# A change to a kernel

A Trainium2 kernel in Tile for eight cores. Each change is traced through the code before it is run; then its result is given, and at the end why.

## The inputs

From the reference program:

~~~python
kernel_name = 'mk_recurrent_d1_jaxref_r2_96d178'
~~~

The reference program's inputs, by name, type and shape, before any split over the cores:

~~~text
L0_attn_x: bfloat16 [8, 1024, 512]
L0_attn_local_qkv_w: bfloat16 [512, 384]
L0_attn_sparse_qkv_w: bfloat16 [512, 384]
L0_attn_memory_bank: bfloat16 [64, 128]
L0_attn_memory_proj_w: bfloat16 [512, 128]
L0_attn_mem_out_w: bfloat16 [256, 128]
L0_attn_mem_out_b: bfloat16 [128]
L0_attn_pred_in_w: bfloat16 [512, 128]
L0_attn_pred_in_b: bfloat16 [128]
L0_attn_pred1_w: bfloat16 [128, 256]
L0_attn_pred1_b: bfloat16 [256]
L0_attn_pred2_w: bfloat16 [256, 128]
L0_attn_pred2_b: bfloat16 [128]
L0_attn_warboss_w: bfloat16 [512, 512]
L0_attn_warboss_b: bfloat16 [512]
L0_ffn_w1: bfloat16 [512, 2048]
L0_ffn_b1: bfloat16 [2048]
L0_ffn_w2: bfloat16 [2048, 512]
L0_ffn_b2: bfloat16 [512]
~~~

## The kernel

This version passes the check below.

~~~python
import concourse.tile as tile
from concourse import libnrt, mybir
from concourse.masks import make_identity
BF = mybir.dt.bfloat16
F32 = mybir.dt.float32
I32 = mybir.dt.int32
ALU = mybir.AluOpType
ACTF = mybir.ActivationFunctionType
AX = mybir.AxisListType
T = 1024
D = 512
H = 128
NT = T // 128
SCALE = float(H) ** -0.5
KTOP = 102
NCNT = 5
GROUPS = ((0, 5),), ((5, 3),)
NA = 5
def input_shard_spec():
    return {"L0_attn_x": (("core_a", "core_b", "hbm"), None, None)}
def kernel(tc, ins, outs):
    nc = tc.nc
    out = outs[0]
    I = {k[3:]: v for k, v in ins.items()}
    x = I["attn_x"]
    import contextlib
    es = contextlib.ExitStack()
    with es:
        cst = es.enter_context(tc.tile_pool(name="cst", bufs=1))
        wk = es.enter_context(tc.tile_pool(name="wk", bufs=2))
        ps = es.enter_context(tc.psum_pool(name="ps", bufs=2))
        dr = es.enter_context(tc.tile_pool(name="dr", bufs=1, space=_dram()))
        def ct(shape, dt=BF, name=None):
            return cst.tile(shape, dt, name=name, tag=name)
        xt = [ct([128, D], BF, f"x{i}") for i in range(NT)]
        for i in range(NT):
            (nc.sync if i % 2 == 0 else nc.scalar).dma_start(out=xt[i][:], in_=x[0, i * 128:(i + 1) * 128, :])
        def load(shape, name, src, eng=nc.sync):
            t = ct(shape, BF, name)
            eng.dma_start(out=t[:], in_=src)
            return t
        def chunks(w):
            return w.rearrange("(c p) n -> p c n", p=128)
        wqkv_s = load([128, 4, 384], "wqkvs", chunks(I["attn_sparse_qkv_w"]))
        wpi = load([128, 4, 128], "wpi", chunks(I["attn_pred_in_w"]))
        bsm = ct([128, 5], BF, "bsm")
        for j, k in enumerate(["attn_pred_in_b", "attn_mem_out_b", "attn_pred2_b"]):
            nc.sync.dma_start(out=bsm[:, j:j + 1], in_=I[k].rearrange("(p c) -> p c", c=1))
        nc.sync.dma_start(out=bsm[:, 3:5], in_=I["attn_pred1_b"].rearrange("(c p) -> p c", p=128))
        wp1 = load([128, 256], "wp1", I["attn_pred1_w"][:, :])
        wqkv_l = load([128, 4, 384], "wqkvl", chunks(I["attn_local_qkv_w"]))
        b1 = load([128, 16], "b1", I["ffn_b1"].rearrange("(c p) -> p c", p=128))
        w1 = [load([128, 4, 512], f"w1_{j}", chunks(I["ffn_w1"][:, j * 512:(j + 1) * 512])) for j in range(4)]
        wmem = load([128, 4, 128], "wmem", chunks(I["attn_memory_proj_w"]))
        mb = load([64, 128], "mb", I["attn_memory_bank"][:, :])
        mo = load([128, 2, 128], "mo", chunks(I["attn_mem_out_w"]))
        wp2 = load([128, 2, 128], "wp2", chunks(I["attn_pred2_w"]))
        w2 = [load([128, 4, 512], f"w2_{j}", chunks(I["ffn_w2"][j * 512:(j + 1) * 512, :])) for j in range(4)]
        wb = load([128, 4, 512], "wb", chunks(I["attn_warboss_w"]))
        b2r = load([128, 512], "b2r", I["ffn_b2"][:].partition_broadcast(128))
        wbr = load([1, 512], "wbr", I["attn_warboss_b"].rearrange("(p n) -> p n", p=1))
        ident = ct([128, 128], BF, "ident")
        make_identity(nc, ident[:])
        ones1 = ct([128, 1], BF, "ones1")
        nc.gpsimd.memset(ones1[:], 1.0)
        onesr = ct([1, 128], BF, "onesr")
        nc.gpsimd.memset(onesr[:], 1.0)
        halfc = ct([128, 8], F32, "halfc")
        nc.gpsimd.memset(halfc[:], 0.5)
        nhalf = ct([128, 8], F32, "nhalf")
        nc.gpsimd.memset(nhalf[:], -0.5)
        mone = ct([128, 8], F32, "mone")
        nc.gpsimd.memset(mone[:], -1.0)
        iota8 = ct([128, 8], F32, "iota8")
        for j in range(8):
            nc.gpsimd.memset(iota8[:, j:j + 1], float(j))
        warm = ct([128, 512], BF, "warm")
        nc.vector.memset(warm[:], 0.0)
        def warm_up(n, src, tag="S"):
            p = ps.tile([128, T if tag == "S" else 512], F32, name=tag, tag=tag)
            for _ in range(n):
                nc.tensor.matmul(p[:, 0:512], src[:, 0:128], src[:, 0:512], start=True, stop=True)
        warm_up(11, warm)
        xnT = ct([128, 4, T], BF, "xnT")
        def layernorm(i):
            st = wk.tile([128, 6], F32, name="st")
            mv = wk.tile([128, 2], F32, name="mv")
            nc.vector.bn_stats(out=st[:], in_=xt[i][:])
            nc.vector.bn_aggr(out=mv[:], in_=st[:])
            rs = wk.tile([128, 2], F32, name="rs")
            nc.gpsimd.tensor_scalar(rs[:, 1:2], mv[:, 1:2], 1e-5, None, ALU.add)
            nc.gpsimd.tensor_tensor(out=rs[:, 0:1], in0=rs[:, 1:2], in1=nhalf[:, 0:1], op=ALU.pow)
            xn = wk.tile([128, D], BF, name="xn")
            nc.vector.tensor_scalar(xn[:], xt[i][:], mv[:, 0:1], rs[:, 0:1], ALU.subtract, ALU.mult)
            tp = ps.tile([128, NT, 128], BF, name="at", tag="at")
            for c in range(4):
                nc.tensor.transpose(tp[:, c, :], xn[:, c * 128:(c + 1) * 128], ident[:])
            nc.scalar.copy(out=xnT[:, :, i * 128:(i + 1) * 128], in_=tp[:, 0:4, :])
            if i < 4:
                warm_up(2, xn)
        def proj_half(dst, w_ap, n, evac):
            p = ps.tile([128, 512], F32, name="mm", tag="mm")
            for c in range(4):
                nc.tensor.matmul(p[:], w_ap(c), xnT[:, c, n * 512:(n + 1) * 512], start=c == 0, stop=c == 3)
            evac(dst[:, n * 512:(n + 1) * 512], p[:])
        qs, ks = ct([128, T], BF, "qs"), ct([128, T], BF, "ks")
        ql, kl = ct([128, T], BF, "ql"), ct([128, T], BF, "kl")
        h1 = ct([128, T], BF, "h1")
        h2 = ct([128, 2, T], BF, "h2")
        xp = ct([128, T], BF, "xp")
        kn = ct([128, NT, 132], BF, "kn")
        combT = ct([128, 4, T], BF, "combT")
        nc.gpsimd.memset(kn[:, :, 128:129], 1.0)
        def vscale(o, i):
            nc.vector.tensor_scalar(o, i, SCALE, None, ALU.mult)
        def vcopy(o, i):
            nc.vector.tensor_copy(out=o, in_=i)
        def hidden(n, evac):
            proj_half(h1, lambda c: wpi[:, c, :], n, evac)
        v = ct([128, NT, 256], BF, "v")
        def values(i, copy):
            p = ps.tile([128, 512], F32, name="mm", tag="mm")
            for k in range(2):
                for h, w in enumerate((wqkv_l, wqkv_s)):
                    for c in range(4):
                        nc.tensor.matmul(p[:, k * 256 + h * 128:k * 256 + (h + 1) * 128], xnT[:, c, (i + k) * 128:(i + k + 1) * 128],
                                         w[:, c, 256:384], start=c == 0, stop=c == 3)
            copy(out=v[:, i:i + 2, :], in_=p[:].rearrange("p (k f) -> p k f", k=2))
        for n in range(2):
            for i in range(n * 4, n * 4 + 4):
                layernorm(i)
            if n:
                hidden(0, lambda o, i: nc.scalar.activation(out=o, in_=i, func=ACTF.Identity, bias=bsm[:, 0:1], scale=1.0))
                values(0, nc.scalar.copy)
                values(2, nc.scalar.copy)
            proj_half(ks, lambda c: wqkv_s[:, c, 128:256], n, lambda o, i: nc.scalar.copy(out=o, in_=i))
            proj_half(qs, lambda c: wqkv_s[:, c, 0:128], n, vscale)
            tp = ps.tile([128, NT, 128], BF, name="at", tag="at")
            for j in range(4):
                nc.tensor.transpose(tp[:, j, :], ks[:, (n * 4 + j) * 128:(n * 4 + j + 1) * 128], ident[:])
            nc.scalar.copy(out=kn[:, n * 4:n * 4 + 4, 0:128], in_=tp[:, 0:4, :])
        pc = ps.tile([128, 512], F32, name="mm", tag="mm")
        for i in range(NT):
            nc.tensor.matmul(pc[:, 0:129], kn[:, i, 0:128], kn[:, i, 0:129], start=i == 0, stop=i == NT - 1)
        C = ct([128, 132], BF, "C")
        nc.vector.tensor_scalar(C[:, 0:129], pc[:, 0:129], 1.0 / T, None, ALU.mult)
        cq = ct([128, T], BF, "cq")
        for n in range(2):
            p = ps.tile([128, 512], F32, name="mm", tag="mm")
            sl = slice(n * 512, (n + 1) * 512)
            nc.tensor.matmul(p[:], C[:, 0:128], qs[:, sl], start=True, stop=True)
            nc.vector.tensor_tensor(out=cq[:, sl], in0=p[:], in1=qs[:, sl], op=ALU.mult)
        pm = ps.tile([128, 512], F32, name="mm", tag="mm")
        for i in range(NT):
            sl = slice(i * 128, (i + 1) * 128)
            nc.tensor.matmul(pm[:, i:i + 1], cq[:, sl], ones1[:], start=True, stop=True)
            nc.tensor.matmul(pm[:, 8 + i:9 + i], qs[:, sl], C[:, 128:129], start=True, stop=True)
        mom = ct([128, 16], F32, "mom")
        nc.vector.tensor_copy(out=mom[:], in_=pm[:, 0:16])
        sd = ct([128, 8], F32, "sd")
        t0 = ct([128, 8], F32, "t0")
        nc.gpsimd.tensor_tensor(out=sd[:], in0=mom[:, 8:16], in1=mom[:, 8:16], op=ALU.mult)
        nc.gpsimd.tensor_tensor(out=sd[:], in0=mom[:, 0:8], in1=sd[:], op=ALU.subtract)
        nc.gpsimd.tensor_scalar(sd[:], sd[:], 1e-12, None, ALU.max)
        nc.gpsimd.tensor_tensor(out=sd[:], in0=sd[:], in1=halfc[:], op=ALU.pow)
        nc.gpsimd.tensor_scalar(t0[:], sd[:], 1.2816, None, ALU.mult)
        nc.gpsimd.tensor_tensor(out=t0[:], in0=t0[:], in1=mom[:, 8:16], op=ALU.add)
        negm = ct([128, NT], F32, "negm")
        Pt = [ct([128, T], F32, f"P{i}") for i in range(NT)]
        kth, pick, fix = (ct([128, NT], F32, n) for n in ("kth", "pick", "fix"))
        nc.gpsimd.memset(fix[:], 0.0)
        fb = ct([128, T], F32, "fb")
        fb8 = ct([128, 8], F32, "fb8")
        den = ct([128, 2 * NT], F32, "den")
        def scores(q, k, i):
            s = ps.tile([128, T], F32, name="S", tag="S")
            for n in range(2):
                nc.tensor.matmul(s[:, n * 512:(n + 1) * 512], q[:, i * 128:(i + 1) * 128], k[:, n * 512:(n + 1) * 512], start=True, stop=True)
            return s
        junk_a = ct([128, T], BF, "junk_a")
        gp = nc.gpsimd
        class Search:
            def __init__(self, i0, G, miss):
                self.i0, self.G, self.miss = i0, G, miss
                self.s = {}
                self.cols = slice(i0, i0 + G)
                self.X = ct([128, 3, G], F32, f"X{i0}")
                self.B = ct([128, 2, 2, G], F32, f"B{i0}")
                self.M = ct([128, 3, 1, G], F32, f"M{i0}")
                self.W = ct([128, 2, 2, G], F32, f"W{i0}")
                self.V = ct([128, 4, G], F32, f"V{i0}")
                self.best = ct([128, 2, G], F32, f"best{i0}")
                self.tau = ct([128, G], F32, f"tau{i0}")
                self.g9 = ct([128, G], F32, f"g9{i0}")
                self.idx = ct([128, G], I32, f"idx{i0}")
                self.ridx = ct([128, G], F32, f"ridx{i0}")
                self.fidx = ct([128, G], F32, f"fidx{i0}")
            def scores(self, j):
                i = self.i0 + j
                self.s[j] = scores(qs, ks, i)
                nc.vector.tensor_reduce(out=negm[:, i:i + 1], in_=self.s[j][:], axis=AX.X, op=ALU.max, negate=True)
            def weights(self, j):
                i = self.i0 + j
                nc.scalar.activation(out=Pt[i][:], in_=self.s[j][:], func=ACTF.Exp, bias=negm[:, i:i + 1], scale=1.0)
            def init(self):
                gp.tensor_scalar(self.g9[:], sd[:, self.cols], 9.0 / 360.0, None, ALU.mult)
                gp.tensor_tensor(out=self.X[:, 0, :], in0=t0[:, self.cols], in1=negm[:, self.cols], op=ALU.add)
            def step(self, it, between={}):
                G, X, B, M, W, V = self.G, self.X, self.B, self.M, self.W, self.V
                nc.scalar.activation(out=X[:, 2, :], in_=X[:, 0, :], func=ACTF.Exp)
                for j in range(G):
                    nc.scalar.activation(out=junk_a[:], in_=Pt[self.i0 + j][:], func=ACTF.Sign, scale=-1.0,
                                         bias=X[:, 2, j:j + 1], accum_out=X[:, 1, j:j + 1])
                    for f in between.get(self.i0 + j, ()):
                        f()
                if it == 0:
                    gp.tensor_scalar(V[:, 0, :], X[:, 1, :], -829.0, None, ALU.add)
                    gp.tensor_tensor(out=V[:, 0, :], in0=V[:, 0, :], in1=self.g9[:], op=ALU.mult)
                    for side in range(2):
                        gp.tensor_tensor(out=B[:, side, 0, :], in0=X[:, 0, :], in1=V[:, 0, :], op=ALU.subtract)
                        gp.tensor_scalar(B[:, side, 1, :], X[:, 1, :], -8.0, 9 * 829.0, ALU.mult, ALU.add)
                gp.tensor_scalar(M[:, 1, 0, :], X[:, 1, :], 829.0, None, ALU.is_lt)
                gp.tensor_scalar(M[:, 0:3:2, 0, :], X[:, 1:2, :].to_broadcast([128, 2, G]), 829.0, None, ALU.is_ge)
                gp.tensor_tensor(out=W[:], in0=X[:, 0:2, :].unsqueeze(1).to_broadcast([128, 2, 2, G]), in1=M[:, 1:3, :, :].to_broadcast([128, 2, 2, G]), op=ALU.mult)
                gp.tensor_tensor(out=B[:], in0=B[:], in1=M[:, 0:2, :, :].to_broadcast([128, 2, 2, G]), op=ALU.mult)
                gp.tensor_tensor(out=B[:], in0=B[:], in1=W[:], op=ALU.add)
                if it < NCNT - 1:
                    gp.tensor_tensor(out=W[:, 0, :, :], in0=B[:, 1, :, :], in1=B[:, 0, :, :], op=ALU.subtract)
                    gp.tensor_scalar(V[:, 0, :], W[:, 0, 1, :], 1.0, None, ALU.max)
                    gp.tensor_tensor(out=V[:, 0, :], in0=V[:, 0, :], in1=mone[:, 0:G], op=ALU.pow)
                    gp.tensor_scalar(V[:, 1, :], B[:, 0, 1, :], -1.0, 829.0, ALU.mult, ALU.add)
                    gp.tensor_tensor(out=V[:, 1, :], in0=V[:, 1, :], in1=W[:, 0, 0, :], op=ALU.mult)
                    gp.tensor_tensor(out=V[:, 3, :], in0=V[:, 1, :], in1=V[:, 0, :], op=ALU.mult)
                    gp.tensor_tensor(out=X[:, 0, :], in0=B[:, 0, 0, :], in1=V[:, 3, :], op=ALU.add)
                    return
                gp.tensor_scalar(M[:, 0, 0, :], B[:, 0, 1, :], 821.5, None, ALU.is_ge)
                gp.tensor_scalar(M[:, 1, 0, :], B[:, 0, 1, :], 821.5, None, ALU.is_lt)
                gp.tensor_tensor(out=B[:], in0=B[:], in1=M[:, 0:2, :, :].to_broadcast([128, 2, 2, G]), op=ALU.mult)
                gp.tensor_tensor(out=self.best[:], in0=B[:, 0, :, :], in1=B[:, 1, :, :], op=ALU.add)
                gp.tensor_scalar(self.ridx[:], self.best[:, 1, :], 0.5, -411.25, ALU.mult, ALU.add)
                gp.tensor_copy(out=self.idx[:], in_=self.ridx[:])
                gp.tensor_copy(out=self.fidx[:], in_=self.idx[:])
                gp.tensor_scalar(V[:, 0, :], self.best[:, 1, :], 821.5, None, ALU.is_lt)
                gp.tensor_scalar(V[:, 1, :], self.best[:, 1, :], 836.5, None, ALU.is_gt)
                gp.tensor_tensor(out=self.miss, in0=V[:, 0, :], in1=V[:, 1, :], op=ALU.add)
            def taus(self):
                nc.scalar.activation(out=self.tau[:], in_=self.best[:, 0, :], func=ACTF.Exp)
            def finish(self, j):
                i = self.i0 + j
                mk = wk.tile([128, T], F32, name="mk", tag="mk", bufs=1)
                nc.vector.scalar_tensor_tensor(out=mk[:], in0=Pt[i][:], scalar=self.tau[:, j:j + 1], in1=Pt[i][:], op0=ALU.is_lt, op1=ALU.mult)
                m8 = wk.tile([128, 16], F32, name="m8")
                nc.vector.max(out=m8[:, 0:8], in_=mk[:])
                nc.vector.scalar_tensor_tensor(out=m8[:, 8:16], in0=iota8[:], scalar=self.fidx[:, j:j + 1], in1=m8[:, 0:8], op0=ALU.is_equal, op1=ALU.mult, accum_out=pick[:, i:i + 1])
            def settle(self, j):
                i = self.i0 + j
                nc.vector.tensor_tensor(out=kth[:, i:i + 1], in0=pick[:, i:i + 1], in1=fix[:, i:i + 1], op=ALU.max)
        dense = []
        def fill(n):
            for _ in range(min(n, len(dense))):
                dense.pop(0)()
        for n in range(2):
            dense.append(lambda n=n: proj_half(kl, lambda c: wqkv_l[:, c, 128:256], n, vcopy))
            dense.append(lambda n=n: proj_half(ql, lambda c: wqkv_l[:, c, 0:128], n, vscale))
        for i in range(4, NT, 2):
            dense.append(lambda i=i: values(i, nc.vector.tensor_copy))
        def prediction_out(n):
            sl = slice(n * 512, (n + 1) * 512)
            p = ps.tile([128, 512], F32, name="mm", tag="mm")
            for c in range(2):
                nc.tensor.matmul(p[:], wp2[:, c, :], h2[:, c, sl], start=c == 0, stop=c == 1)
            nc.vector.tensor_scalar(combT[:, 3, sl], p[:], bsm[:, 2:3], None, ALU.add)
        hT = ct([128, 16, T], BF, "hT")
        def ffn1(n, wc):
            sl = slice(n * 512, (n + 1) * 512)
            p = ps.tile([128, 512], F32, name="mm", tag="mm")
            for c in range(4):
                nc.tensor.matmul(p[:], w1[wc // 4][:, c, (wc % 4) * 128:(wc % 4 + 1) * 128], xnT[:, c, sl], start=c == 0, stop=c == 3)
            nc.vector.tensor_scalar(hT[:, wc, sl], p[:], b1[:, wc:wc + 1], 0.0, ALU.add, ALU.max)
        for n in range(2):
            for wc in range(16):
                dense.append(lambda n=n, wc=wc: ffn1(n, wc))
        mbT = ct([128, 64], BF, "mbT")
        mbo = ct([64, 128], BF, "mbo")
        mse = ct([128, NT, 64], F32, "mse")
        msm = ct([128, NT], F32, "msm")
        mss = ct([128, NT], F32, "mss")
        msb = ct([128, NT, 64], BF, "msb")
        mwT = ct([64, NT, 128], BF, "mwT")
        def memory_in():
            for n in range(2):
                proj_half(xp, lambda c: wmem[:, c, :], n, vcopy)
            tp = ps.tile([128, NT, 128], BF, name="at", tag="at")
            nc.tensor.transpose(tp[:, 0, 0:64], mb[:], ident[0:64, 0:64])
            vcopy(mbT[:], tp[:, 0, 0:64])
        def memory_scores():
            p = ps.tile([128, 512], F32, name="at", tag="at")
            nc.tensor.matmul(p[0:64, 0:128], mbT[:], mo[:, 1, :], start=True, stop=True)
            vcopy(mbo[:], p[0:64, 0:128])
            p = ps.tile([128, 512], F32, name="at", tag="at")
            for i in range(NT):
                nc.tensor.matmul(p[:, i * 64:(i + 1) * 64], xp[:, i * 128:(i + 1) * 128], mbT[:], start=True, stop=True)
            pv = p[:].rearrange("p (i m) -> p i m", m=64)
            nc.vector.tensor_reduce(out=msm[:], in_=pv, axis=AX.X, op=ALU.max)
            nc.vector.tensor_tensor(out=mse[:], in0=pv, in1=msm[:].unsqueeze(2).to_broadcast([128, NT, 64]), op=ALU.subtract)
        def memory_exp():
            nc.scalar.activation(out=mse[:], in_=mse[:], func=ACTF.Exp)
        def memory_out():
            nc.vector.tensor_reduce(out=mss[:], in_=mse[:], axis=AX.X, op=ALU.add)
            nc.vector.reciprocal(out=mss[:], in_=mss[:])
            nc.vector.tensor_tensor(out=msb[:], in0=mse[:], in1=mss[:].unsqueeze(2).to_broadcast([128, NT, 64]), op=ALU.mult)
            tp = ps.tile([128, NT, 128], BF, name="at", tag="at")
            for i in range(NT):
                nc.tensor.transpose(tp[0:64, i, :], msb[:, i, :], ident[:])
            vcopy(mwT[:], tp[0:64, :, :])
        def memory_done():
            for n in range(2):
                sl = slice(n * 512, (n + 1) * 512)
                p = ps.tile([128, 512], F32, name="mm", tag="mm")
                nc.tensor.matmul(p[:], mo[:, 0, :], xp[:, sl], start=True, stop=False)
                nc.tensor.matmul(p[:], mbo[:], mwT[:, n * 4:(n + 1) * 4, :], start=False, stop=True)
                nc.vector.tensor_scalar(combT[:, 2, sl], p[:], bsm[:, 1:2], None, ALU.add)
        rden = ct([128, 2 * NT], F32, "rden")
        nml = ct([128, NT], F32, "nml")
        class Attend:
            def __init__(self, head, i):
                self.head, self.i, self.col = head, i, head * NT + i
            def scores(self):
                i = self.i
                if self.head == 0:
                    self.s = scores(ql, kl, i)
                    nc.vector.tensor_reduce(out=nml[:, i:i + 1], in_=self.s[:], axis=AX.X, op=ALU.max, negate=True)
            def weights(self):
                i, c = self.i, self.col
                self.pb = wk.tile([128, T], BF, name="pb")
                if self.head == 0:
                    nc.scalar.activation(out=self.pb[:], in_=self.s[:], func=ACTF.Exp, bias=nml[:, i:i + 1], scale=1.0, accum_out=den[:, c:c + 1])
                else:
                    nc.vector.scalar_tensor_tensor(out=self.pb[:], in0=Pt[i][:], scalar=kth[:, i:i + 1], in1=Pt[i][:], op0=ALU.is_ge, op1=ALU.mult,
                                                   accum_out=den[:, c:c + 1])
            def norm(self):
                c = self.col
                nc.vector.reciprocal(out=rden[:, c:c + 1], in_=den[:, c:c + 1])
            def turn(self):
                self.tp = ps.tile([128, NT, 128], BF, name="at", tag="at")
                for j in range(NT):
                    nc.tensor.transpose(self.tp[:, j, :], self.pb[:, j * 128:(j + 1) * 128], ident[:])
            def copy(self):
                self.pT = wk.tile([128, NT, 128], BF, name="pT")
                nc.scalar.copy(out=self.pT[:], in_=self.tp[:])
            def product(self):
                h = self.head
                self.o = ps.tile([128, 512], F32, name="at", tag="at")
                for j in range(NT):
                    nc.tensor.matmul(self.o[:, 0:128], self.pT[:, j, :], v[:, j, h * 128:(h + 1) * 128], start=j == 0, stop=j == NT - 1)
            def scaled(self):
                self.on = wk.tile([128, 128], BF, name="on")
                nc.scalar.activation(out=self.on[:], in_=self.o[:, 0:128], func=ACTF.Copy, scale=rden[:, self.col:self.col + 1])
        def done(heads, tag="at"):
            tp2 = ps.tile([128, NT, 128], BF, name=tag, tag=tag)
            for j, a in enumerate(heads):
                nc.tensor.transpose(tp2[:, j, :], a.on[:], ident[:])
            for j, a in enumerate(heads):
                vcopy(combT[:, a.head, a.i * 128:(a.i + 1) * 128], tp2[:, j, :])
        class Out:
            def __init__(self, i):
                self.i = i
            def ffn2(self, q):
                i = self.i
                if q == 0:
                    self.pz = ps.tile([128, 512], F32, name="mm", tag="mm")
                for wc in range(4 * q, 4 * q + 4):
                    nc.tensor.matmul(self.pz[:], hT[:, wc, i * 128:(i + 1) * 128], w2[wc // 4][:, wc % 4, :], start=wc == 0, stop=wc == 15)
            def biased(self):
                self.z = wk.tile([128, 512], F32, name="z", bufs=3)
                nc.vector.tensor_tensor(out=self.z[:], in0=self.pz[:], in1=b2r[:], op=ALU.add)
            def gate_act(self):
                self.th = wk.tile([128, 512], F32, name="th", bufs=1)
                nc.scalar.activation(out=self.th[:], in_=self.z[:], func=ACTF.Tanh, scale=0.5)
            def gate(self):
                self.gg = wk.tile([128, 512], BF, name="gg", bufs=3)
                nc.vector.scalar_tensor_tensor(out=self.gg[:], in0=self.th[:], scalar=1.0, in1=self.z[:], op0=ALU.add, op1=ALU.mult)
            def mix(self):
                i = self.i
                self.pso = ps.tile([128, T], F32, name="S", tag="S")[:, 0:512]
                nc.tensor.matmul(self.pso, onesr[:], wbr[:], start=True, stop=False)
                for c in (2, 3, 0):
                    nc.tensor.matmul(self.pso, combT[:, c, i * 128:(i + 1) * 128], wb[:, c, :], start=False, stop=False)
            def mix_sparse(self):
                i = self.i
                nc.tensor.matmul(self.pso, combT[:, 1, i * 128:(i + 1) * 128], wb[:, 1, :], start=False, stop=True)
            def final(self):
                i = self.i
                so = wk.tile([128, 512], F32, name="so")
                nc.vector.scalar_tensor_tensor(out=so[:], in0=self.pso, scalar=0.5, in1=self.gg[:], op0=ALU.mult, op1=ALU.mult)
                (nc.vector if i == NT - 1 else nc.gpsimd).tensor_tensor(out=xt[i][:], in0=so[:], in1=xt[i][:], op=ALU.add)
        L = [Attend(0, i) for i in range(NT)]
        P = [Attend(1, i) for i in range(NT)]
        O = [Out(i) for i in range(NT)]
        AHEAD = 2
        for i in range(NT):
            for q in range(3):
                dense.append(lambda i=i, q=q: O[i].ffn2(q))
            dense.append(lambda i=i: (O[i].ffn2(3), O[i].biased()))
        class Phase:
            def __init__(self, groups):
                self.i0, self.G = groups[0][0], sum(g[1] for g in groups)
                self.last = self.i0 + self.G - 1
                self.miss = ct([128, self.G], BF, f"miss{self.i0}")
                self.count = ct([1, 1], I32, f"count{self.i0}")
                self.flags = ct([1, 128 * self.G], BF, f"flags{self.i0}")
                self.parts = [Search(i, g, self.miss[:, i - self.i0:i - self.i0 + g]) for i, g in groups]
            def part(self, i):
                s = [s for s in self.parts if s.i0 <= i < s.i0 + s.G][0]
                return s, i - s.i0
            def scores(self, i):
                s, j = self.part(i)
                s.scores(j)
            def weights(self, i):
                s, j = self.part(i)
                s.weights(j)
            def finish(self, i):
                s, j = self.part(i)
                s.finish(j)
            def settle(self, i):
                s, j = self.part(i)
                s.settle(j)
            def init(self):
                for s in self.parts:
                    s.init()
            def taus(self):
                for s in self.parts:
                    s.taus()
            def step(self, it, between):
                for s in self.parts:
                    s.step(it, between)
            def tally(self):
                nc.scalar.dma_start(out=self.flags[:].rearrange("o (p g) -> o p g", g=self.G), in_=self.miss[:])
            def rescue(self):
                G = self.G
                nc.vector.tensor_reduce(out=self.count[:], in_=self.flags[:], axis=AX.X, op=ALU.max)
                rv = nc.values_load(self.count[0:1, 0:1], engines=(mybir.EngineType.DVE,), min_val=0, max_val=128)
                with tc.If(rv > 0):
                    for i in range(self.i0, self.i0 + G):
                        src = Pt[i]
                        for r in range((KTOP - 1) // 8):
                            nc.vector.max(out=fb8[:], in_=src[:])
                            nc.vector.match_replace(out=fb[:], in_to_replace=fb8[:], in_values=src[:], imm_value=-1.0)
                            src = fb
                        nc.vector.max(out=fb8[:], in_=src[:])
                        nc.vector.tensor_copy(out=fix[:, i:i + 1], in_=fb8[:, (KTOP - 1) % 8:(KTOP - 1) % 8 + 1])
        NB = NT - NA
        S0, S1 = (Phase(g) for g in GROUPS)
        def finish(i):
            (S0 if i < NA else S1).finish(i)
        def settle(i):
            (S0 if i < NA else S1).settle(i)
        def prediction_in():
            for n in range(2):
                sl = slice(n * 512, (n + 1) * 512)
                for c in range(2):
                    p = ps.tile([128, 512], F32, name="at", tag="at")
                    nc.tensor.matmul(p[:], wp1[:, c * 128:(c + 1) * 128], h1[:, sl], start=True, stop=True)
                    nc.scalar.activation(out=h2[:, c, sl], in_=p[:], func=ACTF.Gelu, bias=bsm[:, 3 + c:4 + c], scale=1.0)
                fill(1)
        recv = [dr.tile([8, 128, D], BF, name=f"recv{i}", tag=f"recv{i}") for i in range(NT)]
        cc = es.enter_context(tc.collective(replica_groups=[list(range(8))], shared_outs=[r[:] for r in recv], sems=NT))
        def gather(tiles):
            for arm in tc.SwitchCoreId([mybir.EngineType.Pool, mybir.EngineType.SP]):
                rank = arm.logical % 8
                base = arm.logical - rank
                def phys(r):
                    return libnrt.logical_to_physical_core_id(base + r, arm.node_id_4)
                root = phys(0)
                if rank == 0:
                    if tiles[0] == 0:
                        cc.wait_entry_barrier(synchronizes=[r[:] for r in recv])
                    inc = sum(bin(libnrt.get_dma_mask_from_physical(phys(r), root)).count("1") for r in range(1, 8))
                    for i in tiles:
                        rows = slice(i * 128, (i + 1) * 128)
                        nc.sync.dma_start(out=out[0, rows, :], in_=xt[i][:])
                        cc.wait_inc(cc.sems[i], inc, acquire=[recv[i][:]])
                        nc.sync.dma_start(out=out[1:8, rows, :], in_=recv[i][1:8])
                else:
                    pa = libnrt.PhysicalAddress.from_phys(root, node_id=arm.node_id_4)
                    for i in tiles:
                        cc.remote_dma(recv[i][rank], xt[i][:], remote_sem=cc.sems[i], pid=pa.pnc, routing_id=pa.rid,
                                      dma_engine_mask=libnrt.get_dma_mask_from_physical(arm.pa.phys, root))
        ACT, PE, DVE = mybir.EngineType.Activation, mybir.EngineType.PE, mybir.EngineType.DVE
        with tc.manual_schedule(engines={ACT}):
            for i in range(NA):
                S0.scores(i)
                S0.weights(i)
            S0.init()
            hidden(1, lambda o, i: nc.vector.tensor_scalar(o, i, bsm[:, 0:1], None, ALU.add))
            fill(14)
            for k in range(5):
                if k < NB:
                    S1.scores(NA + k)
                if k:
                    L[k - 1].scores()
                if k == 3:
                    memory_in()
                    memory_scores()
                between = {}
                if k >= 3:
                    between[1] = [L[k - 3].scaled, lambda k=k: done([L[k - 3]])]
                    if k == 4:
                        between[2] = [memory_exp]
                S0.step(k, between)
                if k == 0:
                    prediction_in()
                if k >= 2:
                    L[k - 2].copy()
                    L[k - 2].product()
                if k < NB:
                    S1.weights(NA + k)
                if k == NB - 1:
                    S1.init()
                if k:
                    L[k - 1].weights()
                    if k < 4:
                        L[k - 1].norm()
                        L[k - 1].turn()
                if k == 2:
                    prediction_out(0)
                    prediction_out(1)
                if k == 4:
                    memory_out()
                    memory_done()
                fill(6)
            fill(len(dense) - 4 * (NT - AHEAD))
        def local(i, stage):
            if 0 <= i < NT:
                getattr(L[i], stage)()
        def sparse(i, stage):
            if 0 <= i < NT:
                getattr(P[i], stage)()
        def output(i, stage, *a):
            if 0 <= i < NT:
                getattr(O[i], stage)(*a)
        with tc.manual_schedule(engines={ACT, PE, DVE}):
            for s in range(NT + 2):
                if s == 0:
                    S0.taus()
                    S0.tally()
                    L[2].scaled()
                if s == NA:
                    S1.taus()
                    S1.tally()
                heads = [h[i] for h, i in ((P, s - 2), (L, s + 2)) if 0 <= i < NT]
                if s < 4:
                    L[4 + s].scores()
                output(s - 2, "mix")
                if heads:
                    done(heads, "mm")
                local(3 + s, "norm")
                if s < 5:
                    S1.step(s, {})
                sparse(s - 1, "turn")
                local(3 + s, "turn")
                if s < NT:
                    finish(s)
                    if s == 0:
                        S0.rescue()
                    if s == NA:
                        S1.rescue()
                    settle(s)
                output(s - 2, "mix_sparse")
                output(s - 2, "final")
                pieces = (3, 4, 3, 3, 3, 3, 3, 2, 0, 0)[s]
                fill(1 if pieces else 0)
                if s >= NT:
                    warm_up(5 if s == NT else 2, warm, "mm")
                sparse(s - 1, "copy")
                local(3 + s, "copy")
                fill(1 if pieces > 3 else 0)
                sparse(s, "weights")
                sparse(s, "norm")
                sparse(s - 1, "product")
                if s < 4:
                    L[4 + s].weights()
                output(s - 1, "gate_act")
                sparse(s - 1, "scaled")
                fill(1 if pieces else 0)
                local(3 + s, "product")
                local(3 + s, "scaled")
                output(s - 1, "gate")
                fill(1 if pieces > 2 else 0)
                if s >= 2:
                    gather([s - 2])
def _dram():
    import concourse.bass as bass
    return bass.MemoryType.DRAM
~~~

## The check

Each version is built for the chip and then run in the instruction-level simulator with its race detector on. The run must end, and the outputs must be finite and agree with the reference within bounds. A version can fail by a data race, a semaphore race, a deadlock, NaN or inf, wrong values, a read of memory that it has not written, or a refusal by the build. The simulator fills memory that was never written with NaN and refuses most reads of bytes that still belong to an earlier tile. Tile gives a tile its slot at its first write; tiles of one tag take their slots in the order in which the code first writes them, while other ready work may be reordered; a deadlock over slots is found when the kernel is built. The race detector takes semaphore waits and drains, with what follows from them, as order. Queue order serves between TensorE's matmuls and transposes, except in the row-tile case below; on another engine it does not order a compute instruction's write after an earlier compute instruction's read, whatever the distance. It also counts as data races, when nothing orders them, two engines on one PSUM bank and 32-partition quadrant, reads included; two matmuls from different row tiles of one tiling mode into one bank and quadrant; and two Pool instructions in which different Q7 cores both read or both write the same 16 partitions, the cores being counted from each operand's start partition. A wait on an engine's compute instruction covers its earlier compute instructions. Most reads of SBUF or PSUM bytes last written under another tensor's name are refused, padding included.

## Change 1, to the kernel above

~~~diff
--- before.py
+++ after.py
@@ -397,7 +397,7 @@
         L = [Attend(0, i) for i in range(NT)]
         P = [Attend(1, i) for i in range(NT)]
         O = [Out(i) for i in range(NT)]
-        AHEAD = 2
+        AHEAD = 1
         for i in range(NT):
             for q in range(3):
                 dense.append(lambda i=i, q=q: O[i].ffn2(q))
@@ -528,7 +528,7 @@
                 if k == 4:
                     memory_out()
                     memory_done()
-                fill(6)
+                fill(5)
             fill(len(dense) - 4 * (NT - AHEAD))
         def local(i, stage):
             if 0 <= i < NT:
@@ -568,13 +568,12 @@
                     settle(s)
                 output(s - 2, "mix_sparse")
                 output(s - 2, "final")
-                pieces = (3, 4, 3, 3, 3, 3, 3, 2, 0, 0)[s]
-                fill(1 if pieces else 0)
+                n = ((3, 0, 3), (2, 1, 1), (1, 1, 2), (1, 1, 1), (1, 1, 1), (1, 1, 1), (1, 1, 1), (1, 1, 0), (0, 0, 0), (0, 0, 0))[s]
+                fill(n[0])
                 if s >= NT:
                     warm_up(5 if s == NT else 2, warm, "mm")
                 sparse(s - 1, "copy")
                 local(3 + s, "copy")
-                fill(1 if pieces > 3 else 0)
                 sparse(s, "weights")
                 sparse(s, "norm")
                 sparse(s - 1, "product")
@@ -582,11 +581,11 @@
                     L[4 + s].weights()
                 output(s - 1, "gate_act")
                 sparse(s - 1, "scaled")
-                fill(1 if pieces else 0)
+                fill(n[1])
                 local(3 + s, "product")
                 local(3 + s, "scaled")
                 output(s - 1, "gate")
-                fill(1 if pieces > 2 else 0)
+                fill(n[2])
                 if s >= 2:
                     gather([s - 2])
 def _dram():
~~~

### Trace

1. Hunks in order.
- `AHEAD = 2` becomes 1: changes only `fill(len(dense) - 4 * (NT - AHEAD))`.
- `fill(6)` becomes `fill(5)` in the five-trip `k` loop: moves PE and DVE work that uses tag "mm", `hT` and `z`.
- `pieces` is replaced by a ten-entry tuple `n`, and the first fill becomes `fill(n[0])`: same tags.
- The fill after `local(3 + s, "copy")` is removed.
- The fill after `sparse(s - 1, "scaled")` becomes `fill(n[1])`.
- The last fill becomes `fill(n[2])`, ahead of `gather`. No tile, shape or semaphore is added.

2. Length of `dense`. Four entries for `kl`/`ql`, two from `for i in range(4, NT, 2)`, 32 for `ffn1`, and 8 x 4 = 32 for `ffn2`. The total is 70, and the first 38 come before `O[0].ffn2(0)`. Before the change: 14 + 2 (the two `fill(1)` in `prediction_in`) + 5 x 6 = 46 popped, 24 left, and the tail is `fill(0)`. After it: 14 + 2 + 25 = 41, 29 left, and the tail is `fill(29 - 28)`, one entry. So 42 are popped, and the 42nd is `O[0].ffn2(3), O[0].biased()`.

3. Is every remaining entry popped? The tuple sums per step are 6, 4, 4, 3, 3, 3, 3, 2, 0, 0, which add to 28. Exactly 28 remain. The tuple has ten entries and `s` runs over `range(NT + 2)`, 0 to 9, so the index stays in range.

4. Does each `gate_act` find its `z`? Numbering the 28 entries, O[1] holds 1-4, O[2] 5-8, O[3] 9-12, O[4] 13-16, O[5] 17-20, O[6] 21-24, O[7] 25-28. At s=0 `fill(3)` runs O[1] q0-q2, then `fill(3)` at the end runs O[1] q3 with `biased`, and O[2] q0, q1.
- s=1: entries 7, 8 (O[2] biased), then 9, then 10.
- s=2: 11, then 12 (O[3] biased), then 13, 14.
- s=3: 15, 16 (O[4] biased), 17.
- s=4: 18, 19, 20 (O[5] biased).
- s=5: 21, 22, 23.
- s=6: 24 (O[6] biased), 25, 26.
- s=7: 27, 28 (O[7] biased).

`output(s - 1, "gate_act")` needs O[0] at s=1 (biased before the loop), O[1] at s=2 (biased at s=0), O[2] at s=3 (s=1), O[3] at s=4 (s=2), O[4] at s=5 (s=3), O[5] at s=6 (s=4), O[6] at s=7 (s=6), and O[7] at s=8 (s=7). All exist first; no attribute is missing and no unwritten bytes are read.

5. Does `z` with `bufs=3` run out under fixed ACT, PE and DVE order? `z[i]` needs `z[i-3]` finished, and its last reader is `gate` at step i-2.
- z3 is written at s=2; gate(0) ran at s=1.
- z4 at s=3; gate(1) ran at s=2.
- z5 at s=4; gate(2) ran at s=3.
- z6 at s=6; gate(3) ran at s=4.
- z7 at s=7; gate(4) ran at s=5.

The tightest moment is s=1, when `biased` for O[2] comes before gate(0): z0, z1 and z2 fill the three slots and nothing else is asked for. No cycle there.

6. Does "mm" with two buffers deadlock? `pz` is held from q0 until `biased`, and the other takers in this loop are `done(heads, "mm")` near the top of each step and `warm_up(..., "mm")` at s=8, 9. `pz` of i+1 starts only after entry `biased` of i, so at most one is open.
- O[1] opens and closes inside s=0, with no `done` between.
- O[2] spans the `done` of s=1; O[3] that of s=2; O[4] that of s=3; O[5] that of s=4.
- O[6] is opened at s=5 after its `done` and spans that of s=6; O[7] spans that of s=7.

Each open `pz` meets exactly one `done`, so even a strict alternation of two slots gives the next `pz` its turn after the earlier tile is drained. The `vcopy` readers of `done` and `biased` are both DVE, in that written order. At s=8, 9 no `pz` is open.

7. Is any `pz` open in the first phase when another "mm" user comes? Popped counts after trips k=0..4 are 21, 26, 31, 36, 41. Entry 39 (O[0] q0) is reached only in the last `fill(5)`, after `memory_done()` of k=4, whose two "mm" tiles are then complete in order. The final `fill(1)` closes O[0]. Earlier pops are whole `ffn1` or projection entries, each with its own evacuation.

8. The conditional blocks. `tc.If` in `rescue` runs at s=0 and s=5, before the step's fills. After the first phase O[0] is closed, and after s=4 exactly 20 entries are popped, so O[5] is closed. No accumulation group is cut by either block.

9. Do inputs of moved entries precede them? O[0] to O[3] read columns of `hT` from the `n=0` half, O[4] to O[7] from `n=1`; both halves are entries 7-38, all popped by the k=4 fill. `ql`, `kl` and `v` tiles come within the first `fill(14)`, ahead of `L[k - 1].scores()` and the products.

10. Do interleaved matmuls upset the open `pz` sum? `start=wc == 0` is issued once. The Trainium skill's PSUM page says a first matmul clears the written bits of its own 2 KiB bank on the quadrants written. `pz` is 512 fp32, one full bank, and the `done` tile is 8 x 128 bf16, another full bank; two live tiles never share one. The sum survives.

11. Name `n`. It is rebound to a tuple at kernel scope. Deferred lambdas bind `n=n`, and `proj_half`, `prediction_in`, `memory_in`, `memory_done` and `scores` take or loop over their own `n`. `fill(n)` has its own parameter. No late closure reads the tuple.

12. Semaphores and the gather are untouched: `gather([s - 2])` follows `final` of s-2 as before, and entries added ahead of it touch neither `xt` nor `recv`. No new engine or operand appears, so no new pairing on a bank beyond what Tile orders per tile.

13. Weighing. Counts match, every `z` and `pz` has a slot in written order, and all producers precede consumers. The riskiest place is `z` at s=1 with three slots taken, closed by `bufs=3` and gate(0) in the same step. The forecast is a pass.

Verdict before the run: it passes the check (chance of passing: 95 in 100).

### Result

The version passed the check.

## Why change 1 passed

A near version deadlocked:

~~~text
concourse.bass_interp.DeadlockException: Deadlock detected!
Tile z_1442 (needed by I-1443, InstTensorTensor from kernel.py::376) is waiting for a slot of tag 'z' (without tag= or offset=, a tile's tag is its name) of pool 'wk' (bufs=3); all of that tag's slots are held by z_1125, z_1144, z_1375.
Tile S_1492 (needed by I-1493, InstMatmult from kernel.py::386) is waiting for a slot of tag 'S' (without tag= or offset=, a tile's tag is its name) of pool 'ps' (bufs=2); all of that tag's slots are held by S_1386, S_1488.
If the tiles on a line above must be live at the same time, raise bufs= for their tag or give some of them another tag.
[cut]
~~~

From that version to this one:

~~~diff
--- before.py
+++ after.py
@@ -529,5 +529,5 @@
                     memory_out()
                     memory_done()
-                fill(6)
+                fill(5)
             fill(len(dense) - 4 * (NT - AHEAD))
         def local(i, stage):
~~~

The easiest break is slot use of `z`, allocated with `bufs=3` in `biased`. In the last scheduled region DVE runs in written order, so `z` of O[3] cannot be written until `gate` of O[0] has read the first slot, and that `gate` stands late in s=1.

With `fill(5)`, 14 + 2 + 25 = 41 of 70 entries are popped, and the tail `fill(len(dense) - 4 * (NT - AHEAD))` pops one more: O[0] alone is biased before the loop. The tuple then biases O[1] at s=0, O[2] at s=1 and O[3] at s=2, after `gate` of O[0].

The near version has `fill(6)`: 46 popped, 24 left, and the tail asks for 24 - 28 = -4, so it pops nothing. O[0] and O[1] are biased before the loop, and s=0's six pops bias O[2]. At s=1 `fill(n[0])` with 2 reaches O[3]'s `biased` before `output(s - 1, "gate")`. The message fits: `z_1442` waits for the slots of `z_1125`, `z_1144` and `z_1375`, likely O[0] to O[2], while DVE cannot reach the freeing `gate`. The `S_1492` line is likely a knock-on.

The rule, slots per tag and fixed engine order, comes from the code and the check's text; the message names the holders.

On a chip. No chip run of this version is shown, and a pass in the simulator leaves that open.

The trace in hindsight. The forecast was right. Step 5 decided it, on the pop counts of steps 2 to 4: `z` of O[3] comes at s=2, after `gate` of O[0] at s=1. Those counts recount correctly, and the near run confirms that one extra `biased` item ahead of the loop breaks it.

Step 8 is false in "No accumulation group is cut by either block": at s=5 `output(s - 2, "mix")` opens O[3]'s `pso` with `stop=False` before `S1.rescue()`, and `mix_sparse` closes it after. That group is open across the `If`; the tile stays live and the rescue holds no matmul, and the ordering was the same before the change. The passing run settles it for the simulator. Step 6 is also too strong in "Each open `pz` meets exactly one `done`": by its own list O[1] meets none.

To carry over. When queued work is redistributed between a fill ahead of a fixed-order loop and fills inside it, recount the items popped, including a tail count that may go negative, and check that each new tile of a tag follows the reader that frees its slot.
